# A change to a kernel

A Trainium2 kernel in raw Bass. Each change is traced through the code before it is run; then its result is given, and at the end why.

## The inputs

From the reference program:

~~~python
kernel_name = 'mk_seq_postln_d2_jaxref_r8_d3d2a6'
~~~

The reference program's inputs, by name, type and shape:

~~~text
L0_attn_x: float32 [2, 512, 512]
L0_attn_w_qkv: float32 [512, 768]
L0_attn_w_o: float32 [512, 512]
L0_ffn_bases: int8 [4, 512, 512]
L0_ffn_alphas: float32 [4, 512, 1]
L1_attn_in_proj_w: float32 [18560, 512]
L1_attn_conv_w: float32 [10240, 1, 4]
L1_attn_conv_b: float32 [10240]
L1_attn_dt_bias: float32 [128]
L1_attn_A_log: float32 [128]
L1_attn_D: float32 [128]
L1_attn_norm_w: float32 [8192]
L1_attn_out_w: float32 [512, 8192]
L1_ffn_base_W: float32 [512, 512]
L1_ffn_gate_W: float32 [28, 512]
L1_ffn_lora_A: float32 [28, 8, 512]
L1_ffn_lora_B: float32 [28, 512, 8]
~~~

## The kernel

This version passes the check below. Parts that the changes do not touch are left out, as marked.

~~~python
from contextlib import ExitStack
import numpy as np
import concourse.bass as bass
from concourse import mybir
F32 = mybir.dt.float32
F32R = mybir.dt.float32r
BF16 = mybir.dt.bfloat16
I8 = mybir.dt.int8
U32 = mybir.dt.uint32
ALU = mybir.AluOpType
ACT = mybir.ActivationFunctionType
AX_X = mybir.AxisListType.X
P = 128
SEQS, SEQ, DIM = 2, 512, 512
CHUNKS = SEQS * SEQ // P
CPS = SEQ // P
KT = DIM // P
EPS = 1e-5
HEADS, KV_HEADS, HD = 32, 8, 16
REP = HEADS // KV_HEADS
GROUP_COLS = (REP + 2) * HD
# ... lines 22 to 24 left out
SSM_HEADS, HEAD_P, STATE, GROUPS, TAPS = 128, 64, 128, 8, 4
INNER = SSM_HEADS * HEAD_P
UNIT_HEADS = SSM_HEADS // GROUPS // 2
UNIT = UNIT_HEADS * HEAD_P
UT = UNIT // P
# ... lines 30 to 35 left out
SIDE = EXPERTS + LORA
class Named:
# ... lines 38 to 41 left out
    def ps(self, name, shape, dt=F32):
        return self.ctx.enter_context(self.nc.psum_tensor(name, shape, dt))
    def sem(self, name):
        return self.ctx.enter_context(self.nc.semaphore(name))
def wait(eng, sem, value):
    if not (isinstance(value, int) and value <= 0):
        eng.wait_ge(sem, value)
# ... lines 49 to 52 left out
def over(ap, n):
    p, a = ap.shape
    return ap.unsqueeze(2).to_broadcast([p, a, n])
# ... lines 56 to 60 left out
def attention(nc, d, keep):
    with ExitStack() as ctx:
        n = Named(nc, ctx)
        attn, ident, wq_t = keep["attn"], keep["ident"], keep["wq_t"]
        ITS = SEQS * KV_HEADS
# ... lines 66 to 70 left out
        VCOLS = P // REP
        xT = n.sb("xT0", [P, KT, SEQS * SEQ])
        wqkv = n.sb("wqkv", [P, KT, KV_HEADS * GROUP_COLS])
        qkv = n.sb("qkv", [P, ITS, CPS, GROUP_COLS])
# ... lines 75 to 89 left out
        vs = n.sb("v_ones", [P, 2, CPS, VCOLS])
        mx = n.sb("max_cols", [P, CPS, PAIRS, 64], F32R)
        qT = n.sb("qT", [P, 2, PAIRS, SEQ], F32R)
        kT = n.sb("kT", [P, 2, 2, SEQ], F32R)
# ... lines 94 to 96 left out
        top = n.sb("row_max", [P, CPS, REP])
        inv = n.sb("inv_sum", [P, CPS * REP])
# ... lines 99 to 106 stand in the diff
        consts, weight = n.sem("consts"), n.sem("weight_steps")
        proj_done, proj_out = n.sem("proj_done"), n.sem("proj_out")
# ... lines 109 to 113 left out
        o_out, o_flipped = n.sem("o_out"), n.sem("o_flipped")
# ... lines 115 to 146 left out
        def more(it):
            return not (isinstance(it, int) and it == ITS - 1)
        K_UNITS = [[(0, 0)], [(1, 0), (3, 3 * P)], [(2, 0)]]
        BLOCK_AT = {0: 0, 1: 512, 3: 512 + 3 * P, 2: 1024}
        with nc.Block() as block:
            @block.sync
            def _(sp):
# ... lines 154 to 184 stand in the diff
                        src = qs[:, par, c, 2 * j:2 * j + 2].rearrange("p h n -> p (h n)")
                        last = pe.transpose(pF[0:ROWS, b, c * P:(c + 1) * P], src.bitcast(F32), ident[:])
                    last.then_inc(f_done, 1)
                def flip_k(b, par):
                    for c in range(CPS):
                        src = ks[:, par, c].rearrange("p u n -> p (u n)")
                        last = pe.transpose(pF[0:ROWS, b, c * P:(c + 1) * P], src.bitcast(F32), ident[:])
                    last.then_inc(f_done, 1)
                def flip_max(b):
                    for c in range(CPS):
                        src = mx[:, c].rearrange("p j n -> p (j n)")[:, 0:68]
                        last = pe.transpose(pF[0:68, b, c * P:(c + 1) * P], src.bitcast(F32), ident[:])
                    last.then_inc(f_done, 1)
                def for_maxima(b, par, u):
                    qc, heads = UNITS[u]
                    wide = (qc + 1) * P
                    for i, r in enumerate(heads):
                        last = pe.matmul(pF[:, b, i * wide:(i + 1) * wide], qT[0:ROWS, par, r // 2, qc * P:(qc + 1) * P],
                                         kT[0:ROWS, par, r % 2, 0:wide], start=True, stop=True)
                    last.then_inc(f_done, 1)
                def key_scores(it, par, r):
                    for u, unit in enumerate(K_UNITS):
                        wait(pe, exp_done, it * HEADS_K + r * 3 + u - 2)
                        for j, at in unit:
                            wide = (CPS - j) * P
                            pe.matmul(pK[:, u, at:at + wide], kT[0:STACK, par, r % 2, j * P:(j + 1) * P],
                                      qT[0:STACK, par, r // 2, j * P:], start=True, stop=False)
                            last = pe.matmul(pK[:, u, at:at + P], mask_b[:], ident_b[:], start=False, stop=True)
                        last.then_inc(k_done, 1)
                def values(it, par):
# ... lines 215 to 217 left out
                    for j in range(CPS):
                        at = BLOCK_AT[j]
                        for r in range(REP):
                            last = pe.matmul(pO[r * VCOLS:(r + 1) * VCOLS, j * P:], vs[:, par, j],
                                             probsT[:, r, at:at + (CPS - j) * P], start=j == 0, stop=j == CPS - 1)
                    last.then_inc(pv_done, 1)
                def flip_o(it):
                    pe.wait_ge(o_out, it + 1)
                    for c in range(CPS):
                        last = pe.transpose(pO[:, c * P:(c + 1) * P], oT[:, c * P:(c + 1) * P], ident[:])
# ... lines 228 to 233 left out
                def claim_first(what):
                    p = BODY.index(what) - 4
                    if p > 0:
# ... lines 237 to 246 stand in the diff
                        pe.wait_ge(*claimed(it, what))
                        return bank(what)
                    def maxima(lo, hi):
                        for u in range(lo, hi):
# ... lines 251 to 255 left out
                    if not (isinstance(it, int) and it == 0):
# ... lines 257 to 272 left out
                    values(it, par)
                bodies(pe, body)
# ... lines 275 to 288 stand in the diff
                    for v in range(2):
                        m = act.activation(kT[0:ROWS, 1 - par, v], pF[0:ROWS, bank(("k", 0))], ACT.Copy,
                                           scale=select[0:ROWS, v:v + 1])
                    m.then_inc(f_act, 1)
# ... lines 293 to 300 stand in the diff
                        m = act.activation(qT[MAX_AT:STACK, par, j], pF[64 * j:64 * j + 4, bank(("mx", 0))], ACT.Copy)
                    m.then_inc(f_act, 1)
                    if not (isinstance(it, int) and it == 0):
# ... lines 304 to 307 left out
                    for r in range(REP):
                        for u in range(3):
                            act.wait_ge(k_done, it * HEADS_K + r * 3 + u + 1)
                            wide = 2 * P if u == 2 else 4 * P
                            act.activation(probsT[:, r, u * 512:u * 512 + wide], pK[:, u, 0:wide], ACT.Exp,
# ... lines 313 to 316 left out
            def _(dve):
                dve.wait_ge(in_q, 32)
                done = 0
                for k in range(KT):
                    for q in range(QUANT):
# ... lines 322 to 324 left out
                        dve.tensor_tensor(dst, alphas[:, q], bases[:, k, q], ALU.mult).then_inc(weight, 1)
                        done += 1
                        if q:
                            dve.wait_ge(weight, done)
                            dve.tensor_tensor(wq_t[:, k], wq_t[:, k], wtmp[:], ALU.add).then_inc(weight, 1)
                            done += 1
                for k in range(KT):
                    dve.wait_ge(wo_high, k + 1)
                    dve.tensor_tensor(wo_parts[1][:, k], wo[:, k], wo_parts[0][:, k].bitcast(F32), ALU.subtract).then_inc(wo_low, 1)
                def read_fill(it, what, par):
# ... lines 335 to 339 left out
                    if kind == "max":
                        qc, heads = UNITS[i]
                        wide = (qc + 1) * P
                        for n_, r in enumerate(heads):
                            m = dve.tensor_tensor_reduce(pF[:, b, n_ * wide:(n_ + 1) * wide],
                                                         pF[:, b, n_ * wide:(n_ + 1) * wide],
                                                         row_mask[:, CPS * P - wide:], 1.0, MASKED, ALU.add, ALU.max,
                                                         top[:, qc, r:r + 1])
                        m.then_inc(f_dve, 1)
                    else:
                        dve.tensor_copy(qT[0:ROWS, par, i], pF[0:ROWS, b]).then_inc(f_dve, 1)
                def columns(it):
                    dve.wait_ge(*out_of(it, AHEAD[-1]))
                    at = mx[:, :, :, 0:4].rearrange("p c j (h two) -> p (c j) h two", two=2)
                    src = top[:].rearrange("p c (j h) -> p (c j) h", h=2)
                    high, low = at[:, :, :, 0], at[:, :, :, 1]
                    dve.tensor_scalar(high, src, -1.0, None, ALU.mult).then_inc(max_high, 1)
                    dve.wait_ge(max_high, it + 2)
# ... lines 358 to 364 stand in the diff
                        dst = attn[:, :, it, :]
                    else:
                        dst = attn[:, :, bass.ds(it, 1), :].rearrange("p c a n -> p c (a n)")
                    dve.tensor_tensor(dst.rearrange("p c (r e) -> p c r e", r=REP),
                                      o[:, :, 0:HD].rearrange("p (c r) e -> p c r e", r=REP),
                                      inv[:].rearrange("p (c r) -> p c r", r=REP).unsqueeze(3).to_broadcast([P, CPS, REP, HD]),
                                      ALU.mult).then_inc(norm_done, 1)
# ... lines 372 to 375 left out
                def body(it, par):
# ... lines 377 to 379 left out
                    if not (isinstance(it, int) and it == 0):
# ... lines 381 to 388 left out
            def _(pool):
# ... lines 390 to 412 left out
                pool.tensor_copy(kT[MAX_AT:P], select_max[MAX_AT:P].unsqueeze(1).unsqueeze(3)
                                 .to_broadcast([P - MAX_AT, 2, 2, SEQ])).then_inc(consts, 1)
                pool.wait_ge(consts, 17)
                pool.tensor_copy(ident_b[:], ident[:]).then_inc(consts, 1)
                def rotate(it, par):
                    if isinstance(it, int):
                        src = qkv[:, it]
                    else:
                        src = qkv[:, bass.ds(it, 1)].rearrange("p a c n -> p (a c) n")
                    heads = src[:, :, 0:(REP + 1) * HD].rearrange("p c (h i two) -> p c h i two", h=REP + 1, two=2)
                    even, odd = heads[:, :, :, :, 0], heads[:, :, :, :, 1]
                    shape = [P, CPS, REP + 1, HD // 2]
# ... lines 425 to 432 stand in the diff
                    pool.wait_ge(rope, base + 4)
                    for at, (a, b, op) in enumerate(((0, 1, ALU.subtract), (2, 3, ALU.add))):
# ... lines 435 to 439 left out
                    if not (isinstance(it, int) and it < 2):
# ... lines 441 to 446 left out
                    pool.tensor_tensor(q_high, q_in.unsqueeze(2).to_broadcast([P, CPS * REP, 2, HD]),
                                       one[:].unsqueeze(1).to_broadcast([P, CPS * REP, 2, HD]), ALU.mult).then_inc(rope, 1)
                    for u in range(2):
                        pool.tensor_tensor(k_parts[:, :, 3 * u:3 * u + 3:2], k_twice,
                                           one[:].unsqueeze(1).to_broadcast([P, CPS, 2, HD]), ALU.mult).then_inc(rope, 1)
                    pool.wait_ge(rope, base + 11)
                    pool.tensor_tensor(q_low, q_in, q_high[:, :, 0].bitcast(F32), ALU.subtract).then_inc(rope, 1)
                    pool.tensor_tensor(k_parts[:, :, 1:6:3], k_twice, k_parts[:, :, 0:6:3].bitcast(F32),
                                       ALU.subtract).then_inc(rope, 1)
# ... lines 456 to 461 stand in the diff
    def __init__(self):
        self.first = [("x", j, 0) for j in range(UT)] + [("bc", 0, 0), ("bc", 0, 1), ("bc", 1, 0)]
# ... lines 464 to 485 left out
    def emptied(self, g, k, i, sems):
        flat = [(kk, x) for kk, ev in enumerate(self.steps) for x in ev]
        p = sum(len(e) for e in self.steps[:k]) + i - 2
        if p < 0 and isinstance(g, int) and g == 0:
# ... lines 490 to 512 left out
class Front:
    def __init__(self, nc, n):
# ... lines 515 to 533 left out
        self.bc_w_high, self.bc_w_split = n.sem("bc_w_high"), n.sem("bc_w_split")
# ... lines 535 to 546 left out
    def group_tables(self, sp, tables, last, skips, g, ahead):
# ... lines 548 to 551 left out
        sp.dma_start(self.tab[:, 2], last[:, :, heads].to_broadcast([P, CHUNKS, 2 * UNIT_HEADS])).then_inc(self.in_tables, 16)
        sp.dma_start(self.skip[:], indexed(skips, g, ahead).to_broadcast([P, 2 * UNIT_HEADS])).then_inc(self.in_tables, 16)
    def cums(self, sp, cum_rows, g, k, ahead=0):
# ... lines 555 to 557 left out
    def project(self, pe, event, bank, unit, group):
        kind, j, b = event
        w = self.wx if kind == "x" else self.wbc
        if b == 0 and kind == "x":
            pe.wait_ge(self.x_w_split, unit * UT + j + 1)
        elif b == 0:
            pe.wait_ge(self.bc_w_split, group * 2 + j + 1)
        cols = slice(b * SEQ, (b + 1) * SEQ)
        split_product(pe, self.p_mix[:, bank], [lambda k, i=i: w[:, i, j, k] for i in range(2)],
                      [lambda k, x=x: x[:, k, cols] for x in (self.x_high, self.x_low)], KT).then_inc(self.mix_done, 1)
# ... lines 568 to 594 left out
    def bc_high_part(self, dve, loads, j):
        dve.wait_ge(self.in_raw[j], loads * 16)
        dve.tensor_copy(self.wbc[:, 0, j], self.raw[:, j]).then_inc(self.bc_w_high, 1)
# ... lines 598 to 601 left out
    def bc_low_part(self, pool, g, j):
        pool.wait_ge(self.bc_w_high, g * 2 + j + 1)
        pool.tensor_tensor(self.wbc[:, 1, j], self.raw[:, j], self.wbc[:, 0, j].bitcast(F32),
                           ALU.subtract).then_inc(self.bc_w_split, 1)
class Ahead:
    def __init__(self, nc, n, front):
        self.front = front
        width = DIM + SIDE
# ... lines 610 to 627 left out
        self.norm3 = n.sem("norm3")
# ... lines 629 to 633 left out
    def load_lora(self, sp, w):
        for i, (lo, hi) in enumerate(self.HALVES):
            sp.dma_start(self.lora[0:hi - lo, i], w[lo:hi, :]).then_inc(self.in_b4, 16)
    def high_part(self, act, k):
        act.wait_ge(self.in_w4[k], 16)
        act.activation(self.high[k], self.raw[k], ACT.Copy).then_inc(self.w4_high, 1)
# ... lines 640 to 644 left out
    def moments(self, dve, i, src):
        dve.bn_stats(self.stats[:, i % 2], src).then_inc(self.stats_done, 1)
# ... lines 647 to 649 left out
        dve.tensor_scalar(self.mv[:, i, 1:2], self.mv[:, i, 1:2], EPS, None, ALU.add).then_inc(self.var_done, 1)
# ... lines 651 to 653 left out
    def norm(self, dve, i, dst, sem):
        dve.wait_ge(self.rstd_done, i + 1)
        dve.tensor_scalar(dst, dst, self.mv[:, i, 0:1], self.rstd[:, i:i + 1], ALU.subtract, ALU.mult).then_inc(sem, 1)
def layer0_tail(nc, d, keep):
    with ExitStack() as ctx:
        n = Named(nc, ctx)
        attn, ident, wq_t, acc = keep["attn"], keep["ident"], keep["wq_t"], keep["acc"]
        front = keep["front"]
# ... lines 662 to 675 left out
            w_parts = [keep["wo_parts"], [n1.sb(f"w_lin_{part}", [P, KT, DIM], F32R) for part in ("high", "low")]]
# ... lines 677 to 700 left out
        with nc.Block() as block:
# ... lines 702 to 728 left out
            def _(pe):
# ... lines 730 to 769 left out
                for i in range(2 * CHUNKS):
                    c = i % CHUNKS
                    wait(pe, th_out, i - 1)
                    src = (dt if i < CHUNKS else cum)[:, c * P:(c + 1) * P]
                    pe.transpose(pT[:, i % 2, 0:P], src, ident[:]).then_inc(th_done, 1)
                channels(BEFORE_TABLES, len(PLAN.first))
            @block.scalar
            def _(act):
                for i in range(3 * CHUNKS):
                    if 2 <= i < 2 + KT:
                        act.activation(w_parts[1][0][:, i - 2], wq_t[:, i - 2], ACT.Copy).then_inc(w_lin_high, 1)
                    if i == CHUNKS:
                        act.wait_ge(in_dt, 16)
                        act.activation(dt_high[:], w_dt[:], ACT.Copy).then_inc(w_dt_high, 1)
                    act.wait_ge(flipped, i + 1)
                    src = pT[:, i % 2].rearrange("p (k t) -> p k t", k=KT)
# ... lines 786 to 791 left out
                    act.activation(dst, src, ACT.Copy).then_inc(high2, 1)
# ... lines 793 to 815 left out
                for i in range(2 * CHUNKS):
                    act.wait_ge(th_done, i + 1)
                    act.activation((dtT if i < CHUNKS else cumT)[:, i % CHUNKS], pT[:, i % 2, 0:P],
                                   ACT.Copy).then_inc(th_out, 1)
# ... lines 820 to 822 left out
            def _(dve):
                dve.memset(neg_half[:], -0.5).then_inc(const2, 1)
                dve.memset(ones[:], 1.0).then_inc(const2, 1)
                def residual(i):
# ... lines 827 to 830 left out
                    dve.tensor_tensor(dst[:, c], pM[:, i % 2], res[:, c], ALU.add).then_inc(sum_done, 1)
# ... lines 832 to 836 left out
                    dve.tensor_scalar(ve[:, i:i + 1], mv[:, i, 1:2], EPS, None, ALU.add).then_inc(var_done, 1)
                def norm(i):
# ... lines 839 to 841 left out
                    dve.tensor_scalar(dst[:, c], dst[:, c], mv[:, i, 0:1], rstd[:, i:i + 1],
                                      ALU.subtract, ALU.mult).then_inc(norm_done, 1)
# ... lines 844 to 879 left out
                dve.scalar_tensor_tensor(dt[:], dt[:], 0.0, dabs[:], ALU.max, ALU.add).then_inc(scan, 1)
                dve.wait_ge(scan, 1)
                dve.tensor_scalar(dabs[:], dt[:], head_small[:, 2:3], -1.0, ALU.mult, ALU.mult).then_inc(stats_done, 1)
                dve.wait_ge(stats_done, 4 * CHUNKS + 1)
                dve.wait_ge(const2, 2)
                for c in range(CHUNKS):
                    cols = slice(c * P, (c + 1) * P)
                    dve.tensor_tensor_scan(cum[:, cols], ones[:], dabs[:, cols], 0.0, ALU.mult, ALU.add).then_inc(scan, 1)
# ... lines 888 to 904 left out
class Experts:
# ... lines 906 to 908 left out
        front = keep["front"]
# ... lines 910 to 929 left out
        self.xT = (front.x_low[:].rearrange("p k t -> p (k t)")[:, 0:4 * KT * P]
                   .rearrange("p (a i k t) -> p a i k t", a=2, i=2, k=KT))
        self.norm3, self.const4 = self.ahead.norm3, n.sem("const4")
# ... lines 933 to 961 left out
        for i, (lo, hi) in enumerate(self.ahead.HALVES):
# ... lines 963 to 965 left out
        for i, (lo, hi) in enumerate(self.ahead.HALVES):
# ... lines 967 to 980 left out
    def empty(self, act, c):
        act.wait_ge(self.flipped, c + 1)
        wait(act, self.base_read, c - 1)
        act.activation(self.xT[:, c % 2, 0], self.pT[:, c % 2].rearrange("p (k t) -> p k t", k=KT), ACT.Copy).then_inc(self.high4, 1)
    def empty_side(self, act, c):
        act.wait_ge(self.side_done, c + 1)
        wait(act, self.h_done, c - 1)
        act.activation(self.side[:, c % 2], self.pS[:, c % 2, 0:SIDE], ACT.Copy).then_inc(self.side_out, 1)
# ... lines 989 to 994 left out
        for i, (lo, hi) in enumerate(self.ahead.HALVES):
# ... lines 996 to 1007 left out
    def low(self, dve, c):
        dve.wait_ge(self.high4, c + 1)
        dve.tensor_tensor(self.xT[:, c % 2, 1], self.pT[:, c % 2].rearrange("p (k t) -> p k t", k=KT),
                          self.xT[:, c % 2, 0].bitcast(F32), ALU.subtract).then_inc(self.flip_out, 1)
    def choose(self, dve, c):
# ... lines 1013 to 1029 left out
        dve.tensor_scalar(self.gates[:, par, 0], self.iota[:], p[:, 0:1], p[:, 5:6], ALU.is_equal, ALU.mult).then_inc(self.pick_steps, 1)
        then(dve.tensor_scalar(self.gates[:, par, 1], self.iota[:], p[:, 1:2], p[:, 6:7], ALU.is_equal, ALU.mult), 9)
        dve.scalar_tensor_tensor(self.gates[:, par, 0], self.gates[:, par, 0], 1.0, self.gates[:, par, 1],
                                 ALU.mult, ALU.add).then_inc(self.gate_sum, 1)
        dve.wait_ge(self.gate_sum, c + 1)
        wait(dve, self.hflip, c - 1)
        dve.scalar_tensor_tensor(self.h[:, par].rearrange("p (e r) -> p e r", r=RANK),
                                 self.side[:, par, EXPERTS:].rearrange("p (e r) -> p e r", r=RANK), LORA_SCALE,
                                 over(self.gates[:, par, 0], RANK), ALU.mult, ALU.mult).then_inc(self.h_done, 1)
    def finish(self, dve, c):
        dve.wait_ge(self.base_done, c + 1)
        dve.tensor_tensor(self.z[:, c], self.pB[:, c % 2], self.x3[:, c], ALU.add).then_inc(self.z_done, 1)
# ... lines 1042 to 1053 left out
def mixer(nc, d, keep, out):
    with ExitStack() as ctx:
        n = Named(nc, ctx)
        ident, acc, front, ahead = keep["ident"], keep["acc"], keep["front"], keep["ahead"]
# ... lines 1058 to 1060 left out
        wo = n.sb("w_out", [P, 2, UT, DIM], F32R)
# ... lines 1062 to 1066 left out
        exps = n.sb("group_exps", [P, 3, CHUNKS, 2 * UNIT_HEADS])
# ... lines 1068 to 1071 left out
        state = n.sb("state", [P, UNIT_HEADS, HEAD_P])
# ... lines 1073 to 1075 left out
        xskip = n.sb("x_skip", [P, UNIT_HEADS, HEAD_P])
        sg = n.sb("silu_gate", [P, UNIT])
# ... lines 1078 to 1084 left out
        p_gate_intra, p_inter_state = n.ps("p_gate_intra", [P, 2, 512]), n.ps("p_inter_state", [P, 2, 512])
        p_gate, p_intra = p_gate_intra[:, 0], p_gate_intra[:, 1]
        p_inter, p_state = p_inter_state[:, 0], p_inter_state[:, 1]
# ... lines 1088 to 1097 left out
        xs_done, xdt_done, xskip_done = n.sem("xs_done"), n.sem("xdt_done"), n.sem("xskip_done")
        gate_done, sg_done = n.sem("gate_done"), n.sem("sg_done")
        cb_done = n.sem("cb_done")
        inter_done, carried_done = n.sem("inter_done"), n.sem("carried_done")
        st_done, state_steps, state_done = n.sem("st_done"), n.sem("state_steps"), n.sem("state_done")
        skip_sum = n.sem("skip_sum")
        intra_done, y_sum, y_done = n.sem("intra_done"), n.sem("y_sum"), n.sem("y_done")
        sq_done, ms_done, rms_done = n.sem("sq_done"), n.sem("ms_done"), n.sem("rms_done")
# ... lines 1106 to 1111 left out
        def feeds(c):
            return c % CPS != CPS - 1
        PER_HALF = SEQS * (CPS - 1)
        def n_carries(g, k):
            return g * (2 * PER_HALF) + sum(carries(i % CHUNKS) for i in range(k))
        def n_feeds(g, k):
            return g * (2 * PER_HALF) + sum(feeds(i % CHUNKS) for i in range(k))
        def step(g, k):
            return g * STEPS + k
        def flip_index(g, k, back):
# ... lines 1122 to 1124 left out
            if k % CHUNKS == 0:
                return 0 if isinstance(s, int) and s == 0 else 2 * s
# ... lines 1127 to 1130 left out
        with nc.Block() as block:
            @block.sync
            def _(sp):
                def group(g, first, last):
                    for k in range(STEPS):
# ... lines 1136 to 1150 left out
                            sp.wait_ge(out_split, (g * 2 + half + 1) * UT)
                            front.to_stage(sp, d["w_gate"][:, 1 - half], g, half)
# ... lines 1153 to 1159 stand in the diff
                        if k == CHUNKS - 1 and not last:
                            sp.wait_ge(front.x_w_split, (g * 2 + 2) * UT)
# ... lines 1162 to 1177 left out
            def _(pe):
# ... lines 1179 to 1185 left out
                def flip_y(g, k):
                    s = step(g, k)
                    pe.wait_ge(y_done, s + 1)
# ... lines 1189 to 1192 left out
                def project_out(g, k):
# ... lines 1194 to 1198 left out
                    split_product(pe, p_out[:], [lambda j, i=i: yT[:, i, j] for i in range(2)],
                                  [lambda j, i=i: wo[:, i, j] for i in range(2)], UT).then_inc(out_done, 1)
# ... lines 1201 to 1210 left out
                def group(g, first, last):
                    for k in range(STEPS):
# ... lines 1213 to 1218 left out
                        def conv_event(i, e):
                            pe.wait_ge(*PLAN.emptied(g, k, i, freed))
                            front.project(pe, e, PLAN.parity(k, i), g * 2 + half + 1, g + 1)
# ... lines 1222 to 1239 left out
                        else:
                            project_gate(g, k, cols)
# ... lines 1242 to 1248 stand in the diff
                                conv_event(i, e)
                            if c < CHUNKS - 1:
                                project_out(*before)
                        if feeds(c):
# ... lines 1253 to 1257 left out
                                      start=True, stop=True).then_inc(st_done, 1)
                        if (k + 1) % CPS:
# ... lines 1260 to 1266 stand in the diff
                        m.then_inc(intra_done, 1)
                        if c == CHUNKS - 1:
                            project_out(*before)
                groups(pe, group)
                pe.wait_ge(carried_done, n_carries(GROUPS, 0))
                experts.flip(pe, 0)
                flip_y(GROUPS - 1, STEPS - 1)
                pe.wait_ge(state_done, n_feeds(GROUPS, 0))
                experts.flip(pe, 1)
                project_out(GROUPS - 1, STEPS - 1)
# ... lines 1277 to 1280 left out
            def _(act):
                def gate_high_part(unit):
                    act.wait_ge(in_staged, unit * 32 + 16)
                    for k in range(KT):
                        act.activation(wg[:, 0, k], staged[:, k], ACT.Copy).then_inc(gate_high, 1)
                def out_high_part(unit, half):
                    act.wait_ge(in_staged, unit * 32 + 32)
                    for j in range(UT):
                        at_ = UT * (TAPS + 1) + j
                        act.activation(wo[:, 0, j], staged[:, j], ACT.Copy, scale=small[:, half, at_:at_ + 1]).then_inc(out_high, 1)
                gate_high_part(0)
                def empty_x(g, k):
                    act.wait_ge(flip_done, flip_index(g, k, False) + 1)
                    wait(act, xskip_done, step(g, k))
                    act.activation(xtok[:].rearrange("p h e -> p (h e)"), p_flip[:], ACT.Copy).then_inc(flip_out, 1)
                def empty_y(g, k):
# ... lines 1297 to 1299 left out
                    act.activation(yT[:, 0].rearrange("p j t -> p (j t)"), p_flip[:], ACT.Copy).then_inc(y_high, 1)
                def square_y(g, k):
                    act.activation(y[:, k % 2], y[:, k % 2], ACT.Square,
                                   accum_out=ssq[:, k // CHUNKS, k % CHUNKS:k % CHUNKS + 1]).then_inc(sq_done, 1)
                def keep_half(g, k):
                    act.wait_ge(out_done, step(g, k) + 1)
                    act.activation(half_out[:, k % CHUNKS], p_out[:], ACT.Copy).then_inc(out_free, 1)
                def group_exps(g):
                    act.wait_ge(logs_done, g * 4 + 4)
                    wait(act, carried_done, n_carries(g, 0))
# ... lines 1310 to 1318 left out
                def silu_gate(g, k):
                    s = step(g, k)
                    act.wait_ge(gate_done, s + 1)
                    wait(act, y_done, s)
                    act.activation(sg[:], p_gate[:], ACT.Silu).then_inc(sg_done, 1)
# ... lines 1324 to 1395 left out
            def _(dve):
                dve.memset(neg_half[:], -0.5).then_inc(const3, 1)
                def out_low_part(unit, half):
                    for j in range(UT):
                        at_ = UT * (TAPS + 1) + j
                        dve.wait_ge(out_high, unit * UT + j + 1)
                        dve.scalar_tensor_tensor(wo[:, 1, j], staged[:, j], small[:, half, at_:at_ + 1],
                                                 wo[:, 0, j].bitcast(F32), ALU.mult, ALU.subtract).then_inc(out_split, 1)
                def decay_logs(g):
                    dve.wait_ge(in_tables, g * 64 + 64)
                    dve.tensor_copy(logs[:, 0], tab[:, 0]).then_inc(logs_done, 1)
                    dve.tensor_scalar(neg[:], tab[:, 0], -1.0, None, ALU.mult).then_inc(logs_done, 1)
                    dve.tensor_copy(logs[:, 2], tab[:, 2]).then_inc(logs_done, 1)
                    dve.tensor_tensor(logs[:, 1], tab[:, 2], tab[:, 0], ALU.subtract).then_inc(logs_done, 1)
                def arguments(s, k):
# ... lines 1411 to 1413 left out
                    mine = slice(half * UNIT_HEADS, (half + 1) * UNIT_HEADS)
                    dve.tensor_tensor(decay[:, k % 2], cumB[:], over(logs[:, 0, c, mine], P), ALU.min).then_inc(arg_done, 1)
# ... lines 1416 to 1423 left out
                def mean_square(g, k):
                    c = k % CHUNKS
                    at_ = g * CHUNKS + c
                    dve.wait_ge(sq_done, step(g, k) + 1)
                    dve.tensor_scalar(mean_sq[:, c, 0:1], ssq[:, 0, c:c + 1], ssq[:, 1, c:c + 1], 1.0 / GROUP_W,
                                      ALU.add, ALU.mult).then_inc(ms_done, 1)
                    dve.wait_ge(ms_done, at_ * 2 + 1)
                    dve.tensor_scalar(mean_sq[:, c, 1:2], mean_sq[:, c, 0:1], EPS, None, ALU.add).then_inc(ms_done, 1)
                def out_sum(g, k):
# ... lines 1433 to 1436 left out
                    dve.scalar_tensor_tensor(acc[:, c], p_out[:], rms[:, c:c + 1], acc[:, c],
                                             ALU.mult, ALU.add).then_inc(out_free, 1)
                    dve.wait_ge(out_free, step(g, k) + 1)
                    dve.scalar_tensor_tensor(acc[:, c], half_out[:, c], rms[:, c:c + 1], acc[:, c],
                                             ALU.mult, ALU.add).then_inc(both_done, 1)
                def make_y(g, k):
                    s, c = step(g, k), k % CHUNKS
                    dve.wait_ge(intra_done, s + 1)
                    if carries(c):
# ... lines 1446 to 1458 stand in the diff
                        ahead.moments(dve, i, acc[:, i])
                        if i:
                            ahead.norm(dve, i - 1, acc[:, i - 1], ahead.norm3)
                def group(g, first, last):
# ... lines 1463 to 1466 left out
                    for k in range(STEPS):
                        half, c = divmod(k, CHUNKS)
                        s = step(g, k)
                        mine = slice(half * UNIT_HEADS, (half + 1) * UNIT_HEADS)
# ... lines 1471 to 1473 left out
                        if half == 0:
# ... lines 1475 to 1477 left out
                            dve.tensor_tensor(cb[:, c], p_mix[:, bank, P:2 * P], causal[:], ALU.mult).then_inc(cb_done, 1)
                        if c == 1:
                            arguments(s + 1, k + 1)
                        if k == 0:
                            dve.wait_ge(exps_done, g + 1)
                            dve.wait_ge(group_done, g * 3 + 1)
                            dve.tensor_tensor(dtend[:], dtg[:], exps[:, 1], ALU.mult).then_inc(group_done, 1)
# ... lines 1485 to 1489 left out
                        if c == 0:
                            arguments(s + 1, k + 1)
# ... lines 1492 to 1504 stand in the diff
                            dve.wait_ge(exp_done, s + 1)
                            decay_logs(g + 1)
# ... lines 1507 to 1520 left out
                        taps_of(events)
                        if summed and c:
# ... lines 1523 to 1531 stand in the diff
                            nf = n_feeds(g, k)
# ... lines 1533 to 1540 stand in the diff
                                dve.tensor_tensor(flat, p_state[:], flat, ALU.add).then_inc(state_done, 1)
                            else:
                                dve.tensor_copy(flat, p_state[:]).then_inc(state_done, 1)
                        make_y(g, k)
                        if summed and c == 0:
# ... lines 1546 to 1551 stand in the diff
                out_sum(GROUPS - 1, STEPS - 2)
                mean_square(GROUPS - 1, STEPS - 1)
# ... lines 1554 to 1563 left out
            def _(pool):
# ... lines 1565 to 1578 left out
                def skip_part(s, mine):
                    wait(pool, y_sum, s)
                    pool.tensor_tensor(xskip[:], xtok[:], over(dg[:, mine], HEAD_P), ALU.mult).then_inc(xskip_done, 1)
                def group(g, first, last):
                    for k in range(STEPS):
                        half, c = divmod(k, CHUNKS)
                        s = step(g, k)
                        mine = slice(half * UNIT_HEADS, (half + 1) * UNIT_HEADS)
# ... lines 1587 to 1589 left out
                        if feeds(c):
                            wait(pool, st_done, n_feeds(g, k))
                            pool.tensor_tensor(xs[:], xtok[:], over(dtend[:, c, mine], HEAD_P),
                                               ALU.mult).then_inc(xs_done, 1)
                        wait(pool, intra_done, s)
                        pool.tensor_tensor(xdt[:], xtok[:], over(dtg[:, c, mine], HEAD_P),
                                           ALU.mult).then_inc(xdt_done, 1)
                        if c:
                            skip_part(s, mine)
# ... lines 1599 to 1601 left out
                        pool.tensor_tensor(decay[:, k % 2], decay[:, k % 2],
                                           cb[:, c].unsqueeze(1).to_broadcast([P, UNIT_HEADS, P]),
                                           ALU.mult).then_inc(decay_done, 1)
                        if c == 0:
                            skip_part(s, mine)
# ... lines 1607 to 1612 left out
                        if last and k == 2 * CHUNKS - 1:
                            for i in range(KT):
# ... lines 1615 to 1623 stand in the diff
                groups(pool, group)
                inverse_rms(GROUPS - 1, STEPS - 1)
                pool.wait_ge(inter_done, n_carries(GROUPS, 0))
# ... lines 1627 to 1630 left out
def build(nc, d, out):
    cum_rows = nc.dram_tensor("cum_rows", [GROUPS, 2, CHUNKS, UNIT_HEADS * P], F32, kind="Internal").ap()
    last_row = nc.dram_tensor("last_row", [1, CHUNKS, SSM_HEADS], F32, kind="Internal").ap()
    token_tables = nc.dram_tensor("token_tables", [P, 2, CHUNKS, SSM_HEADS], F32, kind="Internal").ap()
    with ExitStack() as ctx:
# ... lines 1636 to 1644 left out
        keep["attn"] = n.sb("attn", [P, CPS, SEQS * KV_HEADS, REP * HD])
        keep["wq_t"] = n.sb("wq_t", [P, KT, DIM])
        with ExitStack() as lasting:
            with ExitStack() as early:
                n0 = Named(nc, early)
                keep["x0"] = n0.sb("x0", [P, CHUNKS, DIM], side="right")
                keep["wo_parts"] = [n0.sb(f"w_o_{part}", [P, KT, DIM], F32R, side="right") for part in ("high", "low")]
# ... lines 1652 to 1707 left out
~~~

## The check

Each version is built for the chip and then run in the instruction-level simulator with its race detector on. The run must end, and the outputs must be finite and agree with the reference within bounds. A version can fail by a data race, a semaphore race, a deadlock, NaN or inf, wrong values, a read of memory that it has not written, or a refusal by the build. The simulator fills memory that was never written with NaN and refuses most reads of bytes that still belong to an earlier tile.

## Change 1, to the kernel above

~~~diff
--- before.py
+++ after.py
@@ -99,8 +99,8 @@
         oT = n.sb("oT", [P, SEQ])
         x0, wo, wo_parts = keep["x0"], keep["acc"][:, 0:KT], keep["wo_parts"]
         pF = n.ps("pF", [P, 4, 512])
-        pK = n.ps("pK", [P, 3, 512])
-        pO = n.ps("pO", [P, 512])
+        pKO = n.ps("pKO", [P, 4, 512])
+        pK, pO = pKO[:, 0:3], pKO[:, 3]
         in_first, in_second = [n.sem(f"in_first{k}") for k in range(KT)], n.sem("in_second")
         in_tab, in_q = n.sem("in_tab"), n.sem("in_q")
         in_wo, in_x0, wo_high, wo_low = n.sem("in_wo"), n.sem("in_residual"), n.sem("w_o_high_done"), n.sem("w_o_low_done")
@@ -154,31 +154,36 @@
                 for k in range(KT):
                     sp.dma_start(xT[:, k, 0:SEQ], d["xT"][k * P:(k + 1) * P, 0:SEQ]).then_inc(in_first[k], 16)
                     sp.dma_start(wqkv[:, k], d["wqkv"][k * P:(k + 1) * P, :]).then_inc(in_first[k], 16)
-                sp.dma_start(xT[:, :, SEQ:], d["xT"].rearrange("(k p) t -> p k t", p=P)[:, :, SEQ:]).then_inc(in_second, 16)
                 sp.dma_start(cos[:], d["cos"]).then_inc(in_tab, 16)
                 sp.dma_start(sin[:], d["sin"]).then_inc(in_tab, 16)
                 sp.dma_start(bases[:], d["bases"].rearrange("(k p) q o -> p k q o", p=P)).then_inc(in_q, 16)
                 sp.dma_start(alphas[:].rearrange("p q o -> p (q o)"),
                              d["alphas"].to_broadcast([P, QUANT * DIM])).then_inc(in_q, 16)
+                sp.dma_start(xT[:, :, SEQ:], d["xT"].rearrange("(k p) t -> p k t", p=P)[:, :, SEQ:]).then_inc(in_second, 16)
                 sp.dma_start(wo, d["w_o"].rearrange("(k p) n -> p k n", p=P)).then_inc(in_wo, 16)
                 sp.dma_start(x0[:], d["x"].rearrange("(c p) n -> p c n", p=P)).then_inc(in_x0, 16)
                 sp.wait_ge(in_x0, 16)
             @block.tensor
             def _(pe):
                 width = KV_HEADS * GROUP_COLS
-                for c in range(CHUNKS):
+                PARTS = ((0, 512), (512, width))
+                def project(c, parts):
                     if c == CPS:
                         pe.wait_ge(in_second, 16)
-                    if c >= 2:
+                    if c % CPS >= 2 and parts[0] == PARTS[0]:
                         pe.wait_ge(proj_out, c - 1)
-                    for lo, hi in ((0, 512), (512, width)):
+                    bank_of = pF if c < CPS else pKO
+                    for lo, hi in parts:
                         for k in range(KT):
                             if c == 0 and lo == 0:
                                 pe.wait_ge(in_first[k], 32)
-                            last = pe.matmul(pF[:, 2 * (c % 2) + lo // 512, 0:hi - lo], xT[:, k, c * P:(c + 1) * P],
+                            last = pe.matmul(bank_of[:, 2 * (c % 2) + lo // 512, 0:hi - lo], xT[:, k, c * P:(c + 1) * P],
                                              wqkv[:, k, lo:hi], start=k == 0, stop=k == KT - 1)
-                    last.then_inc(proj_done, 1)
-                pe.wait_ge(proj_out, CHUNKS)
+                    if parts[-1] == PARTS[1]:
+                        last.then_inc(proj_done, 1)
+                for c in range(CPS + 2):
+                    project(c, PARTS)
+                pe.wait_ge(proj_out, CPS)
                 pe.wait_ge(consts, CONSTS)
                 def flip_q(b, par, j):
                     for c in range(CPS):
@@ -237,10 +242,14 @@
                         pe.wait_ge(*out_of(-1, BODY[p]))
                     return bank(what)
                 stacks(-1, 1, claim_first)
+                project(CPS + 2, PARTS)
                 pe.wait_ge(*out_of(-1, ("q", 1)))
                 pe.wait_ge(*out_of(-1, ("k", 0)))
                 for u in range(len(UNITS)):
                     for_maxima(claim_first(("max", u)), 0, u)
+                    if u in (3, 5):
+                        project(CPS + 3, PARTS[u // 2 - 1:u // 2])
+                pe.wait_ge(proj_out, CHUNKS)
                 def body(it, par):
                     ahead = more(it)
                     def claim(what):
@@ -275,14 +284,18 @@
                 flip_o(ITS - 1)
             @block.scalar
             def _(act):
-                for c in range(CHUNKS):
+                def empty_projection(c):
                     act.wait_ge(proj_done, c + 1)
-                    src = pF[:, 2 * (c % 2):2 * (c % 2) + 2].rearrange("p a n -> p (a n)")[:, 0:KV_HEADS * GROUP_COLS]
+                    src = (pF if c < CPS else pKO)[:, 2 * (c % 2):2 * (c % 2) + 2].rearrange("p a n -> p (a n)")
                     act.activation(qkv[:, c // CPS * KV_HEADS:(c // CPS + 1) * KV_HEADS, c % CPS],
-                                   src.rearrange("p (g n) -> p g n", g=KV_HEADS), ACT.Copy).then_inc(proj_out, 1)
-                act.wait_ge(in_wo, 16)
-                for k in range(KT):
-                    act.activation(wo_parts[0][:, k], wo[:, k], ACT.Copy).then_inc(wo_high, 1)
+                                   src[:, 0:KV_HEADS * GROUP_COLS].rearrange("p (g n) -> p g n", g=KV_HEADS),
+                                   ACT.Copy).then_inc(proj_out, 1)
+                for c in range(CPS + 2):
+                    empty_projection(c)
+                    if c >= 2:
+                        if c == 2:
+                            act.wait_ge(in_wo, 16)
+                        act.activation(wo_parts[0][:, c - 2], wo[:, c - 2], ACT.Copy).then_inc(wo_high, 1)
                 act.wait_ge(consts, CONSTS)
                 def masked_keys(it, par):
                     act.wait_ge(f_done, filled(it, ("k", 0)))
@@ -293,8 +306,10 @@
                 def empty_o(it):
                     act.wait_ge(pv_done, it + 1)
                     wait(act, o_flipped, it)
-                    act.activation(oT[:], pO[:], ACT.Copy).then_inc(o_out, 1)
+                    act.activation(oT[:], pO, ACT.Copy).then_inc(o_out, 1)
                 masked_keys(-1, 1)
+                empty_projection(CPS + 2)
+                empty_projection(CPS + 3)
                 def body(it, par):
                     act.wait_ge(f_done, filled(it, ("mx", 0)))
                     for j in range(PAIRS):
@@ -358,7 +373,7 @@
                     dve.scalar_tensor_tensor(low, src, -1.0, high.bitcast(F32), ALU.mult, ALU.subtract).then_inc(max_done, 1)
                 def normalise(it):
                     dve.wait_ge(o_flipped, it + 1)
-                    o = pO[:].rearrange("p (a e) -> p a e", e=VCOLS)
+                    o = pO.rearrange("p (a e) -> p a e", e=VCOLS)
                     dve.reciprocal(inv[:], o[:, :, HD]).then_inc(inv_done, 1)
                     dve.wait_ge(inv_done, it + 1)
                     if isinstance(it, int):
@@ -425,8 +440,8 @@
                     co = cos[:].unsqueeze(2).to_broadcast(shape)
                     si = sin[:].unsqueeze(2).to_broadcast(shape)
                     base = it * ROPE
-                    if isinstance(it, int) and it < 2:
-                        pool.wait_ge(proj_out, CPS if it == 0 else CHUNKS)
+                    if isinstance(it, int) and it == 0:
+                        pool.wait_ge(proj_out, CPS)
                     wait(pool, rope, base)
                     for n_, (a, t) in enumerate(((even, co), (odd, si), (even, si), (odd, co))):
                         pool.tensor_tensor(prod[:, n_], a, t, ALU.mult).then_inc(rope, 1)
@@ -456,6 +471,8 @@
                     if not (isinstance(it, int) and it < 2):
                         pool.wait_ge(pv_done, it - 1)
                     pool.tensor_copy(vs[:, par, :, 0:HD], src[:, :, (REP + 1) * HD:]).then_inc(v_done, 1)
+                    if isinstance(it, int) and it == 1:
+                        pool.wait_ge(proj_out, CHUNKS)
                 pool.wait_ge(in_tab, 32)
                 bodies(pool, rotate)
 class Plan:
@@ -1153,7 +1170,7 @@
                         if 2 <= c < 2 + UT and not (last and half):
                             unit = g * 2 + half + 1
                             if c < 4 and half:
-                                sp.wait_ge(front.bc_w_split, g * 2 + 4)
+                                sp.wait_ge(front.bc_w_split, g * 2 + 3 + c - 2)
                             else:
                                 sp.wait_ge(front.x_w_split, unit * UT + max(c - 3, 0))
                             front.to_raw(sp, d["w_x"][:, 1 - half], g, half, c - 2)
@@ -1242,7 +1259,7 @@
                             flip_y(*before)
                             if carries(c):
                                 pe.wait_ge(state_done, n_feeds(g, k))
-                                wait(pe, carried_done, n_carries(g, k))
+                                wait(pe, skip_sum, n_carries(g, k))
                                 pe.matmul(p_inter[:], BC[:, 1, cols], state[:].rearrange("p h e -> p (h e)"),
                                           start=True, stop=True).then_inc(inter_done, 1)
                             for i, e in convs:
@@ -1260,7 +1277,7 @@
                             flip_x(g, k + 1)
                         pe.wait_ge(decay_done, s + 1)
                         pe.wait_ge(xdt_done, s + 1)
-                        wait(pe, y_sum, s)
+                        wait(pe, y_done, s)
                         for h in range(UNIT_HEADS):
                             m = pe.matmul(p_intra[:, h * HEAD_P:(h + 1) * HEAD_P], decay[:, k % 2, h], xdt[:, h],
                                           start=True, stop=True)
@@ -1446,13 +1463,12 @@
                         dve.wait_ge(skip_sum, n_carries(g, k) + 1)
                     else:
                         dve.wait_ge(xskip_done, s + 1)
-                    yk = y[:, k % 2]
-                    wait(dve, sq_done, s - 1)
-                    dve.tensor_tensor(yk, p_intra[:], xskip[:].rearrange("p h e -> p (h e)"),
+                    dve.tensor_tensor(p_intra[:], p_intra[:], xskip[:].rearrange("p h e -> p (h e)"),
                                       ALU.add).then_inc(y_sum, 1)
                     dve.wait_ge(sg_done, s + 1)
+                    wait(dve, sq_done, s - 1)
                     dve.wait_ge(y_sum, s + 1)
-                    dve.tensor_tensor(yk, yk, sg[:], ALU.mult).then_inc(y_done, 1)
+                    dve.tensor_tensor(y[:, k % 2], p_intra[:], sg[:], ALU.mult).then_inc(y_done, 1)
                 def ahead_norm(k):
                     for i in ahead.NORMED[k]:
                         dve.wait_ge(both_done, (GROUPS - 1) * CHUNKS + i + 1)
@@ -1492,13 +1508,15 @@
                         if carries(c):
                             nc_ = n_carries(g, k)
                             dve.wait_ge(inter_done, nc_ + 1)
-                            wait(dve, sq_done, s - 1)
-                            carried = y[:, k % 2].rearrange("p (h e) -> p h e", h=UNIT_HEADS)
-                            dve.tensor_tensor(carried, p_inter[:].rearrange("p (h e) -> p h e", h=UNIT_HEADS),
-                                              over(exps[:, 0, c, mine], HEAD_P), ALU.mult).then_inc(carried_done, 1)
+                            carried = p_inter[:].rearrange("p (h e) -> p h e", h=UNIT_HEADS)
+                            dve.tensor_tensor(carried, carried, over(exps[:, 0, c, mine], HEAD_P),
+                                              ALU.mult).then_inc(carried_done, 1)
                             dve.wait_ge(carried_done, nc_ + 1)
                             dve.wait_ge(xskip_done, s + 1)
-                            dve.tensor_tensor(xskip[:], xskip[:], carried, ALU.add).then_inc(skip_sum, 1)
+                            dve.tensor_tensor(xskip[:], carried, xskip[:], ALU.add).then_inc(skip_sum, 1)
+                            if feeds(c):
+                                dve.tensor_tensor(state[:], state[:], over(exps[:, 2, c, mine], HEAD_P),
+                                                  ALU.mult).then_inc(state_steps, 1)
                         if not (first and k == 0) and before[1] >= CHUNKS:
                             mean_square(*before)
                         if k == STEPS - 1 and not last:
@@ -1523,9 +1541,6 @@
                             out_sum(*before)
                         if 3 <= c < 3 + UT and not (last and half):
                             front.x_high_part(dve, g * 5 + 4 + 3 * half + (c - 3) // 2, c - 3)
-                        if k == CHUNKS + 1 and not last:
-                            for j in range(2):
-                                front.bc_high_part(dve, g * 5 + 6, j)
                         if c == 0:
                             out_low_part(g * 2 + half, half)
                         if feeds(c):
@@ -1533,8 +1548,6 @@
                             flat = state[:].rearrange("p h e -> p (h e)")
                             dve.wait_ge(st_done, nf + 1)
                             if carries(c):
-                                dve.tensor_tensor(state[:], state[:], over(exps[:, 2, c, mine], HEAD_P),
-                                                  ALU.mult).then_inc(state_steps, 1)
                                 per = SEQS * (CPS - 2)
                                 before_ = sum(feeds(i % CHUNKS) and carries(i % CHUNKS) for i in range(k))
                                 dve.wait_ge(state_steps, g * (2 * per) + before_ + 1)
@@ -1546,6 +1559,8 @@
                             out_sum(*before)
                         if last and k >= 2 * CHUNKS - 4:
                             ahead_norm(k)
+                        if half and c in (1, 2) and not last:
+                            front.bc_high_part(dve, g * 5 + 6, c - 1)
                 groups(dve, group)
                 y_low_part(GROUPS - 1, STEPS - 1)
                 experts.low(dve, 0)
@@ -1615,9 +1630,8 @@
                                 ahead.low_part(pool, i, gate_done)
                         if 3 <= c < 3 + UT and not (last and half):
                             front.x_low_part(pool, g * 2 + half + 1, c - 3)
-                        if k == CHUNKS + 1 and not last:
-                            for j in range(2):
-                                front.bc_low_part(pool, g + 1, j)
+                        if half and c in (1, 2) and not last:
+                            front.bc_low_part(pool, g + 1, c - 1)
                         if c == CHUNKS - 1 and not (last and half):
                             pool.wait_ge(gate_done, s + 1)
                             gate_low_part(g * 2 + half + 1)
~~~

### Trace

1. Inventory of the diff.
 - PSUM: `pK` (3 banks) and `pO` (1 bank) become views of one four-bank `pKO`.
 - SP: the second half of `xT` loads later.
 - PE: `project` sends chunks 0–3 to `pF` and 4–7 to `pKO`. Chunk 6 follows `stacks`, and chunk 7 is split over units 3 and 5.
 - ACT: empties chunks 0–5 with the `wo_high` copies between them, then 6 and 7 after `masked_keys(-1, 1)`.
 - DVE and ACT use `pO` as an AP.
 - Pool: the `proj_out` wait for CHUNKS moves to the end of `rotate(1)`.
 - Mixer: SP's wait on `bc_w_split` becomes one per j. PE's waits become `skip_sum` (for `p_inter`) and `y_done` (for `p_intra`). DVE computes in place in `p_intra` and `p_inter`. The state decay moves up. The BC weight parts move to the ends of steps 9 and 10.

2. Shapes and space. Banks stay at 4 + 4 = 8. `pKO[:, 0:3]` is [P, 3, 512] and `pKO[:, 3]` is [P, 512], so `pK[:, u, at:at + wide]` and `pO.rearrange("p (a e) -> p a e", e=VCOLS)` stand. The ACT source is [P, 1024] cut to 8·96 = 768 columns, regrouped with g = 8. Each matmul writes 512 or 256 columns of a single bank.

3. Projection banks. Chunks 0 and 1 take `pF` banks 0,1 and 2,3. Chunk 2 waits `proj_out` 1 and chunk 3 waits 2. Chunk 4 (c % 4 = 0) goes to fresh `pKO` banks 0,1 after `in_second`, and chunk 5 to 2,3. Chunk 6 reuses 0,1 after `proj_out` ≥ 5, so chunk 4 is out. Chunk 7 reuses 2,3 after ≥ 6.
 At u = 3, `PARTS[0:1]` writes bank 2 with that wait. At u = 5, `PARTS[1:2]` writes bank 3 with no new wait, but behind the first on PE. `proj_done` rises only with part 1, so ACT cannot read a half-filled chunk. PE matmuls complete in program order, so part 0 is complete as well.

4. Does another use of `pF` or `pKO` meet these? PE waits `proj_out` ≥ CPS before the first flip, so `pF` is empty. `pe.wait_ge(proj_out, CHUNKS)` stands before the bodies, so key scores and values find `pKO` emptied.
 Is there a cycle? ACT needs only `proj_done` 1..6, `in_wo` and `consts`, then the k fill that PE makes in `stacks`. Chunk 6 needs `proj_out` 5, met in ACT's first loop; chunk 7 needs 6, also there. DVE's `wo_low` needs `wo_high` 1..4, made at c = 2..5. No cycle among the printed lines.
 Does unit 5 exist? Units of `(qc + 1) * P` columns in 512 number more than six for REP = 4 (1 + 2 + 4 + 4 if filled whole). The list itself is left out.

5. Pool. `rotate(0)` waits `proj_out` 4, and items 0–7 belong to sequence 0. The second half of `qkv` is first read at item 8, behind the wait for 8 at the end of `rotate(1)`. Chunk 7 depends on maxima of item 0, whose q and k come from `rotate(0)`, so Pool's wait does not block its own producer. Whether an omitted buffer aliases `xT` or `wqkv` is not printed.

6. `p_intra` in place. DVE writes `p_intra + xskip` to `p_intra`, waits `y_sum`, then multiplies by `sg` into `y`. Each instruction has one PSUM tensor input and fp32 output, within the PSUM page of the Trainium skill. PE's next overwrite waits `y_done` ≥ s, the previous step's final read. `xskip` is last read by the `y_sum` instruction, and Pool waits `y_sum`. For `y[:, k % 2]`, `sq_done` ≥ s − 1 covers step s − 2 and now stands before DVE's sole write. The removed early wait went with the removed early write.

7. `p_inter` in place. `carried` is overwritten and `carried_done` waited. Then `xskip = carried + xskip`. The next inter matmul waits `skip_sum` for all earlier carries: with carries at c % 4 ≠ 0 the counts run 0, 1, … and match.
 The moved decay writes `state`, which the inter matmul read. `inter_done` was waited, and that matmul itself followed `state_done`. For k = 1, `state_steps` reaches `before_ + 1` before the add. The next PE read of `state` still waits `state_done`.

8. One late reader was not converted. After the loop PE does `pe.wait_ge(carried_done, n_carries(GROUPS, 0))`, then `experts.flip(pe, 0)`. If `experts.pT` is `p_inter_state`, bank 0 is `p_inter`, still read by the last `skip_sum` after `carried_done`.
 Is that read ordered otherwise? At k = 15 PE runs `project_out(7, 14)` after intra, before the flip. It reuses `p_out`, freed for step 13 by `out_sum` with `out_free`. Leftover calls after the loop start with `out_sum(GROUPS - 1, STEPS - 2)`, which points to `out_sum` lagging two steps; then `out_sum(13)` stands in DVE's step 15, behind the `skip_sum` block. The VectorE queue is strict FIFO, so its increment would carry `skip_sum` with it. The wait inside `project_out`, the rebinding of `before` and the alias are left out. The ordering is probable rather than proven.

9. BC weights. For group g + 1, j = 0 brings `bc_w_split` to 2g + 3 and j = 1 to 2g + 4. SP waits `g * 2 + 3 + c - 2`... at c = 2 this gives 2g + 3, at c = 3 it gives 2g + 4, matching the raw slots 0 and 1 being overwritten. DVE writes high parts at the ends of steps 9 and 10; Pool waits `bc_w_high` 2(g + 1) + j + 1, which are those increments. SP's iteration 11 hangs on step 10's end, while DVE's `x_high_part` for slot 1 is at step 12, so no cycle is printed.
 Could PE ask for BC j = 1 at step 10 or earlier? That would deadlock, since the high part follows `make_y(10)`. The event list in `Plan` is left out.

10. Other readers. `group_exps` waits `carried_done` of the whole group; the final carry at k = 15 stands after the last moved decay (k = 14), so `exps[:, 2]` is no longer read when it is overwritten. `silu_gate` waits `y_done`, unchanged.

11. Weighing. The riskiest access is the flip into `p_inter` after `carried_done`; the `out_free` chain through `project_out(7, 14)` seems to close it. Second is the BC schedule in the unseen plan. All printed counts agree, so a pass is forecast, with a data race as the main alternative.

Verdict before the run: it passes the check (chance of passing: 66 in 100).

### Result

The version failed with a data race.

~~~text
PsumBankConflict: PSUM bank conflict (core 0): PE WRITE(p_inter_state) and the earlier DVE READ(p_inter_state) both use PSUM bank 4, partitions 0-31, and nothing orders them: the earlier instruction is DVE instruction #2694 and engine PE is only synchronized with DVE instructions through #2693.
Prior Instruction I-21255 : DVE TensorTensor wait:S[xskip_done]>=128 out=[dt.float32@x_skip_set:[[512, 128], [1, 512]]] in=[dt.float32@p_inter_state_set:[[1024, 128], [1, 512]], dt.float32@x_skip_set:[[512, 128], [1, 512]]] op=AluOpType.add  update:S[skip_sum]++1
Current Instruction I-12865 :  PE Matmult wait:S[norm3]>=1 out=[dt.float32@p_inter_state_set:[[1024, 128], [1, 128]]] in=[dt.float32@ident_set:[[128, 128], [1, 128]], dt.float32@acc_set:[[4096, 128], [1, 128]]] start_tensor_calc=True stop_tensor_calc=True is_transpose=True tile_size=(128, 128) tile_position=(0, 0) 
~~~

## Trying a fix

Step 8 located this late reader. DVE #2694, I-21255, is step 127's `skip_sum` add (`xskip_done` >= 128); PE's `carried_done` wait reaches only #2693, before flip I-12865. PE must wait for `skip_sum` 96 = `n_carries(GROUPS, 0)` instead, as its loop already does.

~~~diff
--- before.py
+++ after.py
@@ -1286,5 +1286,5 @@
                             project_out(*before)
                 groups(pe, group)
-                pe.wait_ge(carried_done, n_carries(GROUPS, 0))
+                pe.wait_ge(skip_sum, n_carries(GROUPS, 0))
                 experts.flip(pe, 0)
                 flip_y(GROUPS - 1, STEPS - 1)
~~~

Each group has 12 carrying steps, so `skip_sum` ends at 96 and its last increment ends the read of `p_inter`. That add needs `xskip_done` 128 and the last inter matmul, both independent of the flip, so no cycle arises. The failing flip stood after the whole PE loop, so most counts have already run. A second fault in the left-out experts' tail or a wrong value remains possible, but is less likely than a pass. Chance of passing: 90 in 100.

The patched version passed the check.

The run confirms that the changed wait clears the reported race and that no other failure shows in the check; the patched version was not run on a chip. It cures the fault. Only the start of the first flip moves, from behind the scaling of `p_inter` to behind its last read, and the rest of the change is kept. The printed code shows no second wait to mend. The BC hunk was not tested alone.

## Why change 1 failed

The rule that decides is that PE's write to a PSUM bank must be ordered after the last read of that bank by another engine. A wait does this when the count that it waits for is reached only by an increment from that last reader or from something ordered after it. The message shows that the `carried_done` wait stopped one DVE instruction short of it. In the version before the change `carried` lay in `y`, so the `carried_done` instruction was the last reader of `p_inter`, and the old wait sufficed.

The PSUM page of the Trainium skill states the hardware side. A TensorE write beside a VectorE read of one bank and quadrant raises `PSUM_COLLISION` and mostly spoils the read, so the result on a chip can be wrong when the two overlap (not run).

The trace in hindsight. Step 8 went wrong after finding the exact pair. It let an assumed `out_free` chain through `project_out(7, 14)` order them, with that call's wait, the rebinding of `before` (and so which step `out_sum` frees) and the alias of `experts.pT` all unprinted. The message refutes the chain and shows the alias.

Printed code already spoke for the fault. The first flip's guard names `carried_done`, and its neighbour guards the second flip with `state_done`, which suggests that each flip waits on the release of one half of `p_inter_state`. The change itself moved the loop's guard for `p_inter` to `skip_sum`, which makes the unchanged wait after the loop a missed twin.

Step 7 checked only the wait in the loop. Step 11 then said that the chain "seems to close" the pair, on something that step 8 had itself called probable.

To carry over. When an in-place rewrite moves the last read of a PSUM bank to a later instruction, list every wait on the old release semaphore, those after the loop included, and ask of each whether a write to that bank follows it.
